# A change to a kernel

A Trainium2 kernel in raw Bass for eight cores. Each change is traced through the code before it is run; then its result is given, and at the end why.

## The inputs

From the reference program:

~~~python
kernel_name = 'mk_adj_resnorm_d2_adj_256_ad6de9'
~~~

The reference program's inputs, by name, type and shape, before any split over the cores:

~~~text
x: float32 [16, 1024, 256]
adj: float32 [16, 1024, 1024]
L0_gnn_W1: float32 [5, 256, 512]
L0_gnn_b1: float32 [5, 512]
L0_gnn_W2: float32 [5, 512, 256]
L0_gnn_b2: float32 [5, 256]
L0_gnn_fusion_w: float32 [5]
L1_gnn_w_se: float32 [3, 256]
L1_gnn_b_se: float32 [3]
L1_gnn_conv1_w: float32 [256, 256, 1]
L1_gnn_bn1_g: float32 [256]
L1_gnn_bn1_b: float32 [256]
L1_gnn_bn1_m: float32 [256]
L1_gnn_bn1_v: float32 [256]
L1_gnn_conv2_w: float32 [256, 256, 17]
L1_gnn_bn2_g: float32 [256]
L1_gnn_bn2_b: float32 [256]
L1_gnn_bn2_m: float32 [256]
L1_gnn_bn2_v: float32 [256]
L1_gnn_w_msg: float32 [256, 256]
L1_gnn_b_msg: float32 [256]
L1_gnn_w_ih: float32 [768, 512]
L1_gnn_b_ih: float32 [768]
L1_gnn_w_hh: float32 [768, 256]
L1_gnn_b_hh: float32 [768]
~~~

## The kernel

This version passes the check below. Parts that the changes do not touch are left out, as marked.

~~~python
from contextlib import ExitStack
import numpy as np
import concourse.bass as bass
from concourse import mybir
P = 128
NCORES = 8
NB, N, D = 16, 1024, 256
B = NB // NCORES
DC = D // P
NT = N // P
H2 = N // 2
DH = 512
# ... lines 13 to 17 left out
GP = 32
GR = B * GP
TAPS, PAD = 17, 8
NPAIR = (TAPS + 1) // 2
PQ = (N + 2 * PAD) // 4
HQ = PQ + 2
EPS = 1e-5
W3 = 3 * D
# ... lines 26 to 37 left out
    def sem(self, name):
        return self.ctx.enter_context(self.nc.semaphore(f"{self.tag}_{name}"))
class Region:
    def __init__(self, nc, start, size):
        self.nc, self.end, self.limit = nc, start, start + size
    def sb(self, name, shape, dt=F32):
        at = self.end
        self.end += -(-4 * int(np.prod(shape[1:])) // 32) * 32
        assert self.end <= self.limit, (name, self.end - self.limit)
        return self.nc.alloc_sbuf_tensor_at(name, shape, dt, offset=at)
class Shared:
    pass
def products(nc, out, pairs, start=True, stop=True):
    last = None
    steps = [(a, b) for ah, al, bh, bl in pairs for a, b in ((ah, bh), (ah, bl), (al, bh))]
    for k, (a, b) in enumerate(steps):
        last = nc.tensor.matmul(out, a, b, start=start and k == 0, stop=stop and k == len(steps) - 1)
    return last
def whole_program(nc, t):
    with ExitStack() as ctx:
        m = Space(nc, ctx, "f")
        TAP_BYTES = 4 * DC * NPAIR * D
        STREAM_BYTES = 4 * 2 * DC * 2 * PQ
        SLOTS = 3
        at = [-(-nc.sbuf_base // 32) * 32]
# ... lines 63 to 67 left out
        xhi = f.xhi = x_place.sb("xhi", [P, B, DC, N], F32R)
        xlo = f.xlo = x_place.sb("xlo", [P, B, DC, N], F32R)
# ... lines 70 to 72 left out
        f.ylo = pair_place.sb("ylo", [P, DC, B, N], F32R)
        w2_place = Region(nc, pair_place.end - 4 * DC * B * N, TAP_BYTES)
        f.even, f.odd = region(TAP_BYTES), region(TAP_BYTES)
        even = Region(nc, f.even.end, TAP_BYTES).sb("even", [P, DC, NPAIR, D])
        odd = Region(nc, f.odd.end, TAP_BYTES).sb("odd", [P, DC, NPAIR, D])
# ... lines 78 to 86 left out
        f.stream_hi = [region(STREAM_BYTES) for _k in range(SLOTS)]
        f.stream_lo = [region(STREAM_BYTES) for _k in range(SLOTS)]
# ... lines 89 to 91 left out
        f.sums = region(2 * 4 * DC * 2 * H2)
# ... lines 93 to 96 left out
        x1 = Region(nc, f.sums.end, 4 * B * NT * D).sb("x1", [P, B, NT, D])
# ... lines 98 to 106 left out
        A = g.sb("A", [GR, NG, GR])
# ... lines 108 to 110 left out
        wmax, wsum, wrec = [g.sb(n, [GR, 1]) for n in ("wmax", "wsum", "wrec")]
# ... lines 112 to 122 left out
        stats = g.sb("stats", [P, B, NT, 6])
        mv = g.sb("mv", [P, B, NT, 2])
        mark = g.sb("mark", [P, 1])
        veps, rstd, negmean, offset = [g.sb(n, [P, B, NT]) for n in ("veps", "rstd", "negmean", "offset")]
        f.spare = region(nc.sbuf_usable_end // 32 * 32 - at[0])
        ident = f.spare.sb("ident", [P, P])
        bn = f.spare.sb("bn", [P, 2, 4, DC])
        bnp = f.spare.sb("bnp", [P, 2, DC])
        scale = f.spare.sb("scale", [P, 2, DC])
        shift = f.spare.sb("shift", [P, 2, DC])
        minus_scale = f.spare.sb("minus_scale", [P, DC])
        half = f.half = f.spare.sb("half", [P, B * NT])
        pY = [m.bank(f"pY{k}") for k in range(4)]
        pT = [m.bank(f"pT{k}") for k in range(2)]
        pH = [m.bank(f"pH{k}") for k in range(2)]
# ... lines 138 to 142 left out
        w1l = [m.sem(f"w1_loaded{k}") for k in range(NG)]
        w2l = [m.sem(f"w2_loaded{k}") for k in range(NG)]
# ... lines 145 to 151 stand in the diff
        pw = m.sem("degree_powered")
        an = m.sem("adj_rows_normed")
# ... lines 154 to 168 left out
        x1r = m.sem("x1_ready")
# ... lines 170 to 192 left out
        ya = m.sem("y_added")
        yr = m.sem("y_ready")
        PS = (1, 0, 2)
        SUMS = [(c, j, 3 * a + max(0, k - 1)) for a, c in enumerate(PS) for k, j in enumerate((0, 3, 1, 2))]
        NS, ND = len(SUMS), 9
        ADDS = {0: (0,), 3: (1,), 1: (0, 1), 2: (0, 1)}
        START = {j: [(0, 0), (1, 1), (0, 3)] for j in (0, 1, 2)} | {3: [(1, 0), (0, 2), (1, 3)]}
        LAST_USE = [max(n for n, sm in enumerate(SUMS) if sm[2] == k) for k in range(ND)]
        OPS = [(n, odd, co) for n, sm in enumerate(SUMS) if n > 1 for odd in ADDS[sm[1]] for co in range(DC)]
        OPS_TO = [sum(o[0] <= n for o in OPS) for n in range(NS)]
        STREAM_AT = {LAST_USE[k - SLOTS] + 1: k for k in range(SLOTS, ND)}
        DW = PQ - 1
        PHASES = [((0,), range(4, 8)), ((1,), range(4, 8)), ((0, 1), range(1, 4)), ((0, 1), range(0, 1))]
        PHASE_TILES = [[(b, k) for b in bs for k in ks] for bs, ks in PHASES]
        TILES_TO = [sum(len(p) for p in PHASE_TILES[:n + 1]) for n in range(len(PHASES))]
# ... lines 208 to 214 stand in the diff
        def part_of(bank, e):
            bs, ks, _n = UNITS[e]
            return bank[:, 0:len(bs) * len(ks) * P].rearrange("p (b w) -> p b w", b=len(bs))
# ... lines 218 to 226 left out
        def bank_of(step, k):
            return pY[FILLS.index((step, k)) % 4]
        def x_bank(e, ci):
            return pY[ci] if e in (2, 4) else pT[ci]
        def h_bank(e, c):
# ... lines 232 to 238 stand in the diff
            @block.sync
            def _(sp):
                def load_x(e):
                    q, nh = e % 2, 1 - e // 2
                    sp.dma_start(x1[:, q, 4 * nh:4 * nh + 4, :], t["x"][q][:, 4 * nh:4 * nh + 4, :]).then_inc(x_ld[e], 16)
                sp.dma_start(x0T[:], t["l0_xT"]).then_inc(ld, 16)
# ... lines 245 to 251 left out
                for k in range(NG):
                    sp.dma_start(w2[k], t["l0_w2"][:, k]).then_inc(w2l[k], 16)
                    if k == 0:
                        sp.dma_start(b2[:], t["l0_b2"]).then_inc(b2l, 16)
                for e in range(1, 4):
                    load_x(e)
                for i in range(DC):
                    sp.dma_start(even[:, i, :, :], t["conv2_w"][:, i, 0::2, :]).then_inc(wl, 16)
# ... lines 260 to 271 stand in the diff
                nc.gpsimd.memset(ghalf[:, :], -0.5).then_inc(hset, 1)
                nc.gpsimd.memset(half[:, :], -0.5).then_inc(hset, 1)
                nc.gpsimd.memset(odd[:, :, NPAIR - 1, :], 0.0).then_inc(pads, 1)
# ... lines 275 to 277 left out
                def rstd_of(ph):
                    bs, ks = PHASES[ph]
                    at = (slice(None), slice(bs[0], bs[-1] + 1), slice(ks[0], ks[-1] + 1))
                    pool.wait_ge(vep, 2 * ph + 2)
                    h = half[:, 0:len(bs) * len(ks)].rearrange("p (b k) -> p b k", b=len(bs))
                    nc.gpsimd.tensor_tensor(rstd[at], veps[at], h, ALU.pow).then_inc(rst, 1)
                    pool.wait_ge(rst, 2 * ph + 1)
                    nc.gpsimd.tensor_tensor(offset[at], negmean[at], rstd[at], ALU.mult).then_inc(rst, 1)
# ... lines 286 to 334 left out
            def _(act):
# ... lines 336 to 355 left out
                def relu_h(e):
                    bs, cols = span(e)
                    at = slice((PAD + cols.start) // 4, (PAD + cols.stop) // 4)
                    for c in range(DC):
# ... lines 360 to 362 left out
                        nc.scalar.activation(h4[:, 2 * c + bs.start:2 * c + bs.stop, :, at],
                                             part_of(h_bank(e, c), e).rearrange("p b (w r) -> p b r w", r=4), ACT.Relu,
                                             scale=scale[:, 0, c:c + 1], bias=shift[:, 0, c:c + 1]).then_inc(hr, 1)
# ... lines 366 to 370 left out
                def relu_group(k):
                    bank = await_fill("H", k)
                    for e in range(HC):
                        ins = nc.scalar.activation(hT[:, k, e, :], bank[:, e * GR:(e + 1) * GR], ACT.Relu,
                                                   bias=b1[:, k, e:e + 1])
# ... lines 376 to 385 left out
                def high_d(k):
                    a = k % SLOTS
                    for i in range(DC):
# ... lines 389 to 391 left out
                            act.wait_ge(dr, k + 1)
# ... lines 393 to 400 stand in the diff
                                             scale=1.0 - 2 * n).then_inc(mr0, 1)
                (nodes_early, bias_s, hi_rows, exps, hi_msg, hi_A, weights_high, first_gate_weights,
                 nodes_late) = nodes_scalar(act)
                act.dma_start(ident[:], t["ident"]).then_inc(il, 16)
                act.dma_start(b1[:], t["l0_b1"]).then_inc(b1l, 16)
                act.wait_ge(wm, 1)
                nc.scalar.activation(wexp[:, :], fw, ACT.Exp, bias=wmax[:, :], accum_out=wsum[:, :]).then_inc(we, 1)
# ... lines 408 to 465 left out
            def _(v):
# ... lines 467 to 473 left out
                def norm(ph):
                    bs, ks = PHASES[ph]
                    at = (slice(None), slice(bs[0], bs[-1] + 1), slice(ks[0], ks[-1] + 1))
                    for b, k in PHASE_TILES[ph]:
                        nc.vector.bn_stats(stats[:, b, k, :], x1[:, b, k, :]).then_inc(bst, 1)
                    v.wait_ge(bst, TILES_TO[ph])
                    nc.vector.memset(mark[:, :], 0.0)
                    for b, k in PHASE_TILES[ph]:
                        nc.vector.bn_aggr(mv[:, b, k, :], stats[:, b, k, :]).then_inc(bag, 1)
                    v.wait_ge(bag, TILES_TO[ph])
                    nc.vector.tensor_scalar(veps[at], mv[at + (1,)], EPS, None, ALU.add).then_inc(vep, 1)
                    nc.vector.tensor_scalar(negmean[at], mv[at + (0,)], -1.0, None, ALU.mult).then_inc(vep, 1)
# ... lines 486 to 531 left out
                def stream(k):
# ... lines 533 to 542 left out
                    S = h4[:, :, 1::2, :] if c == 1 else Pt[:, :, :, :]
# ... lines 544 to 626 left out
                nc.vector.tensor_tensor(nadjT[:], bank_of("T", 0)[0:GR, 0:NG * GR].rearrange("p (g n) -> p g n", g=NG),
                                        all_groups(dinv), ALU.mult).then_inc(nt, 1)
# ... lines 629 to 710 left out
            def _(pe):
# ... lines 712 to 743 left out
                def bank_free(step, k):
                    fill = FILLS.index((step, k))
                    if fill >= 4:
                        await_read(*FILLS[fill - 4])
# ... lines 748 to 751 left out
                        ins = nc.tensor.transpose(bank_of("T", 0)[0:GR, k * GR:(k + 1) * GR], A[:, k, :], ident[0:GR, 0:GR])
# ... lines 753 to 773 left out
                        ins = nc.tensor.matmul(bank_of("S", k)[0:GR, 0:D], hT[:, k, e, :], w2[k][:, e, :],
                                               start=e == 0, stop=e == HC - 1)
# ... lines 776 to 783 left out
                def conv2(n):
# ... lines 785 to 791 left out
                    for ci in range(DC):
# ... lines 793 to 797 left out
                        for co in range(DC):
# ... lines 799 to 806 left out
                            ins = products(nc, pY[2 * (n % 2) + co][:, :].rearrange("p (b w) -> p b w", b=B), steps,
# ... lines 808 to 839 left out
def nodes_stage(nc, t, m, f):
# ... lines 841 to 846 stand in the diff
    wseh = f.spare.sb("wseh", [P, DC, SR], F32R)
    wsel = f.spare.sb("wsel", [P, DC, SR], F32R)
    wse = f.spare.sb("wse", [P, DC, SR])
# ... lines 850 to 894 stand in the diff
    wh = m.sem("n_weights_hi")
    wo = m.sem("n_weights_lo")
    bs = m.sem("n_biases_summed")
    hs = m.sem("n_constants_set")
    ch_r = m.sem("n_xcT_hi_ready")
    cl_r = m.sem("n_xcT_lo_ready")
# ... lines 901 to 909 left out
    mg_t = m.sem("n_msg_biased")
# ... lines 911 to 917 left out
    alo_r = m.sem("n_A_lo_ready")
# ... lines 919 to 945 stand in the diff
           + [(t["w_msg"][:, k, :], wmstg[:, k, :], wmh[:, k, :], wml[:, k, :]) for k in range(DC)]
# ... lines 947 to 949 left out
    def first(n):
        return n == 0
# ... lines 952 to 980 stand in the diff
            sp.dma_start(place, src).then_inc(wl[n], 16)
        def load_adj(b, n):
            h, k = divmod(n, NT)
# ... lines 984 to 1020 stand in the diff
                sp.dma_start(bmsg[:, k * D:(k + 1) * D], t["b_msg"]).then_inc(mb, 16)
            sp.wait_ge(f.taps_split, f.NS)
            for n in range(4):
                load_adj(0, n)
            sp.wait_ge(f.multiplied, DC * (f.NS - 1))
# ... lines 1026 to 1029 left out
            sp.wait_ge(f.multiplied, DC * f.NS)
            for n in range(NM + 2 * DC, NW):
# ... lines 1032 to 1044 stand in the diff
            pool.wait_ge(f.streams, f.ND)
            nc.gpsimd.memset(ss[:, :, :], 0.0).then_inc(hs, 1)
        def split_c(b, h):
            pool.wait_ge(ch_r, 2 * b + h + 1)
            at = slice(h * H2, (h + 1) * H2)
            nc.gpsimd.tensor_tensor(f.ylo[:, :, b, at], y[:, :, b, at], chi[:, h].bitcast(F32), ALU.subtract).then_inc(cl_r, 1)
        def low_A(b, n):
            pool.wait_ge(ah_r, STEPS * b + n + 1)
# ... lines 1053 to 1077 stand in the diff
            _s, place, hi, _l = WTS[n]
            act.wait_ge(wl[n], 16)
            nc.scalar.copy(hi, place).then_inc(wh, 1)
        def bias_s(b):
            if first(b):
# ... lines 1083 to 1107 left out
        def hi_A(b, n):
# ... lines 1109 to 1111 left out
            if n >= 3:
                act.wait_ge(av, STEPS * b + n - 2)
            elif not first(b):
                act.wait_ge(av, STEPS * b)
            nc.scalar.copy(Ahi[:, n % 3], E[:, n % 4]).then_inc(ah_r, 1)
        def hi_c(b, h):
            act.wait_ge(f.y_ready, DC * (b + 1))
# ... lines 1119 to 1148 stand in the diff
                    hi_A(b, n + 2)
                if first(b) and n in GATE_AT:
                    if GATE_AT[n] == NM + DC:
                        act.wait_ge(f.y_added, 2 * DC)
# ... lines 1153 to 1164 left out
                if n == STEPS - 1:
                    hi_n(b, 1)
                    if nxt:
                        exps(b + 1, 0)
# ... lines 1169 to 1176 stand in the diff
                exps(b + 1, 2)
        def early():
            for n in range(NM):
                weights_high(n)
# ... lines 1181 to 1189 stand in the diff
            _s, place, hi, lo = WTS[n]
            v.wait_ge(wh, n + 1)
            nc.vector.tensor_tensor(lo, place, hi.bitcast(F32), ALU.subtract).then_inc(wo, 1)
        def operands(b, h):
            sl = slice(h * H2, (h + 1) * H2)
            v.wait_ge(vh_r, 2 * b + h + 1)
            nc.vector.tensor_tensor(vlo[:, :], pP[h][0:LR, :], vhi[:, :], ALU.subtract).then_inc(vl_r, 1)
            nc.vector.tensor_scalar(vt[:, 0, :], vhi[:, :], rows[:, 0:1], rows[:, 2:3], ALU.mult, ALU.add).then_inc(vt_r, 1)
            nc.vector.tensor_scalar(vt[:, 1, :], vhi[:, :], rows[:, 3:4], rows[:, 5:6], ALU.mult, ALU.add).then_inc(vt_r, 1)
            v.wait_ge(vl_r, 2 * b + h + 1)
            v.wait_ge(vt_r, 4 * b + 2 * h + 2)
            if not first(b):
                v.wait_ge(d_m, 16 * b)
            nc.vector.scalar_tensor_tensor(Lr[:, sl], vlo[:, :], rows[:, 1:2], vt[:, 0, :], ALU.mult, ALU.add).then_inc(lr_r, 1)
            nc.vector.scalar_tensor_tensor(Rr[:, sl], vlo[:, :], rows[:, 4:5], vt[:, 1, :], ALU.mult, ALU.add).then_inc(lr_r, 1)
            v.wait_ge(lr_r, 4 * b + 2 * h + 2)
# ... lines 1206 to 1211 left out
        def low_msg(b, k):
            if first(b) and k == 0:
                v.wait_ge(mb, 32)
            if k < NT // 2:
                v.wait_ge(mg_m, 4 * b + k + 1)
                if not (first(b) and k < 2):
                    v.wait_ge(mg_l, 4 * b + k - 1)
                nc.vector.tensor_tensor(mt_[:, k % 2, :], pP[k % 2][:, :], bmsg[:, :], ALU.add).then_inc(mg_t, 1)
            if k:
                v.wait_ge(mg_h, 4 * b + k)
                low = msgl[:, 2 * k - 2:2 * k, :].rearrange("p a b -> p (a b)")
                high = msgh[:, 2 * k - 2:2 * k, :].rearrange("p a b -> p (a b)").bitcast(F32)
                nc.vector.scalar_tensor_tensor(low, mt_[:, (k - 1) % 2, :], 0.0, high,
                                               ALU.max, ALU.subtract).then_inc(mg_l, 1)
        def mask(b, n):
            v.wait_ge(e_r, STEPS * b + n + 1)
            v.wait_ge(al[n % 4], 64 * b + 16 * (n // 4) + 16)
            nc.vector.tensor_tensor(E[:, n % 4], E[:, n % 4], adj[:, n % 4], ALU.mult).then_inc(a_r, 1)
        def low_n(b, h):
# ... lines 1231 to 1283 stand in the diff
                    low_msg(b, n + 1)
# ... lines 1285 to 1310 stand in the diff
                mask(b + 1, 2)
        def early():
            for n in range(NM):
                weights_low(n)
# ... lines 1315 to 1327 stand in the diff
            if first(b):
                pe.wait_ge(wo, NM)
                pe.wait_ge(ld, 48)
            for h in range(2):
                sl = slice(h * H2, (h + 1) * H2)
# ... lines 1333 to 1341 left out
        def multiply_msg(b, pair):
# ... lines 1343 to 1346 left out
            for k in (2 * pair, 2 * pair + 1):
                ins = products(nc, pP[pair % 2][:, k % 2 * D:(k % 2 + 1) * D], [
# ... lines 1349 to 1359 left out
        def gather(b, n):
# ... lines 1361 to 1364 left out
            if k == 0 and not (first(b) and h == 0):
                pe.wait_ge(nl_r, 4 * b + 2 * h)
            a = n % 3
            for c in range(DC):
                cs = slice(c * P, (c + 1) * P)
# ... lines 1370 to 1417 stand in the diff
                    dist(b, 3)
                if n in (1, 2) and not first(b):
                    multiply_msg(b, n + 1)
                gather(b, n)
                if nxt and n == 11:
# ... lines 1423 to 1425 left out
            if nxt:
# ... lines 1427 to 1429 left out
                    multiply_msg(b + 1, pair)
# ... lines 1431 to 1446 stand in the diff
    geye = np.zeros((GR, NG, GR), np.float32)
    member = np.zeros((GR, NG), np.float32)
    for g, idx in enumerate(GROUPS):
        for q in range(B):
            rows = GP * q + np.array(idx)
# ... lines 1452 to 1468 left out
def layout(i, c):
    def parts(w):
        return np.ascontiguousarray(w.reshape(-1, P, w.shape[-1]).transpose(1, 0, 2))
    def rep(v, rows=P):
        return np.ascontiguousarray(np.broadcast_to(v, (rows,) + v.shape))
# ... lines 1474 to 1482 left out
    return {
# ... lines 1484 to 1489 left out
        "l0_w2": np.ascontiguousarray(i["L0_gnn_W2"].reshape(NG, HC, P, D).transpose(2, 0, 1, 3)),
        "l0_b1": np.ascontiguousarray(i["L0_gnn_b1"].reshape(NG, HC, P).transpose(2, 0, 1)),
        "l0_b2": rep(i["L0_gnn_b2"], GP),
        "conv1_w": parts(i["L1_gnn_conv1_w"][:, :, 0].T),
        "conv2_w": np.ascontiguousarray(i["L1_gnn_conv2_w"].transpose(1, 2, 0).reshape(DC, P, TAPS, D).transpose(1, 0, 2, 3)),
# ... lines 1495 to 1501 stand in the diff
    from concourse.bass_utils import run_bass_kernel_spmd
    inputs = {k: np.asarray(v) for k, v in inputs.items()}
    in_maps = []
    for core in range(NCORES):
# ... lines 1506 to 1516 left out
~~~

## The check

Each version is built for the chip and then run in the instruction-level simulator with its race detector on. The run must end, and the outputs must be finite and agree with the reference within bounds. A version can fail by a data race, a semaphore race, a deadlock, NaN or inf, wrong values, a read of memory that it has not written, or a refusal by the build. The simulator fills memory that was never written with NaN and refuses most reads of bytes that still belong to an earlier tile.

## Change 1, to the kernel above

~~~diff
--- before.py
+++ after.py
@@ -145,7 +145,6 @@
         b1l = m.sem("b1_loaded")
         b2l = m.sem("b2_loaded")
         wl = m.sem("taps_loaded")
-        x_st = m.sem("x1_stored")
         hset = m.sem("half_set")
         pads = m.sem("pads_zeroed")
         dve = m.sem("dve_chain")
@@ -208,7 +207,6 @@
         UNITS = [((0,), range(4, 8), 4), ((1,), range(4, 8), 8), ((0,), range(1, 4), 11), ((1,), range(1, 4), 14),
                  ((0, 1), range(0, 1), 16)]
         NU = len(UNITS)
-        X1_STORES = 16 * sum(len(u[0]) for u in UNITS)
         def span(e):
             bs, ks, _n = UNITS[e]
             return slice(bs[0], bs[-1] + 1), slice(ks[0] * P, (ks[-1] + 1) * P)
@@ -232,7 +230,7 @@
             return pY[2 + c] if e % 2 else pH[c]
         def all_groups(x):
             return x[:, :].unsqueeze(2).to_broadcast([GR, NG, GR])
-        f.NS, f.ND, f.pY, f.pT, f.pH = NS, ND, pY, pT, pH
+        f.NS, f.ND, f.pY, f.pT, f.pH, f.ident = NS, ND, pY, pT, pH, ident
         f.taps_split, f.multiplied, f.streams, f.y_added, f.y_ready = wo, c2, dr, ya, yr
         nodes_sync, nodes_gpsimd, nodes_scalar, nodes_vector, nodes_tensor = nodes_stage(nc, t, m, f)
         with nc.Block() as block:
@@ -260,12 +258,6 @@
                     sp.dma_start(odd[:, i, 0:TAPS // 2, :], t["conv2_w"][:, i, 1::2, :]).then_inc(wl, 16)
                 nodes_early, nodes_late = nodes_sync(sp)
                 nodes_early()
-                for bs, ks, ready in UNITS:
-                    sp.wait_ge(x1r, ready)
-                    for b in bs:
-                        at = slice(ks[0], ks[-1] + 1)
-                        sp.dma_start(t["x1"][b][:, at, :], x1[:, b, at, :]).then_inc(x_st, 16)
-                sp.wait_ge(x_st, X1_STORES)
                 nodes_late()
             @block.gpsimd
             def _(pool):
@@ -393,8 +385,6 @@
                         ch = slice(2 * i, 2 * i + 2)
                         nc.scalar.copy(Dhi[:, a, ch, :, 0:DW], Dt[:, a, ch, :, 0:DW]).then_inc(dh, 1)
                 def first_sums(n):
-                    if n == 0:
-                        act.wait_ge(x_st, X1_STORES)
                     for co in range(DC):
                         act.wait_ge(c2, DC * n + co + 1)
                         nc.scalar.activation(M0[:, co, n, :], pY[2 * (n % 2) + co][:, :], ACT.Copy,
@@ -841,6 +831,7 @@
     SR = 12
     LR = 16
     XK = 2 * DC
+    BT = NT // 2
     xhi, xlo, y, half = f.xhi, f.xlo, f.y, f.half
     wmh = f.spare.sb("wmh", [P, DC, D], F32R)
     wml = f.spare.sb("wml", [P, DC, D], F32R)
@@ -850,45 +841,52 @@
     bse = f.spare.sb("bse", [SR, 1])
     sel = f.spare.sb("sel", [SK, P])
     rows = f.spare.sb("rows", [LR, 6])
-    stats = f.spare.sb("n_stats", [P, 6])
-    mv = f.spare.sb("n_mv", [P, 2])
+    stats = f.spare.sb("n_stats", [P, BT, 6])
+    mv = f.spare.sb("n_mv", [P, BT, 2])
     mark = f.spare.sb("n_mark", [P, 1])
-    veps = f.spare.sb("n_veps", [P, 1])
-    rstd = f.spare.sb("n_rstd", [P, 1])
+    veps = f.spare.sb("n_veps", [P, BT])
+    rstd = f.spare.sb("n_rstd", [P, BT])
+    offset = f.spare.sb("n_offset", [P, BT])
+    gbias = f.spare.sb("gbias", [P, 2, 3 * DC])
+    rz_bias = f.spare.sb("rz_bias", [P, 2 * DC])
+    hid_bias = f.spare.sb("hid_bias", [P, DC])
     wmstg = Region(nc, f.spare.end, 2048).sb("wmstg", [P, DC, D])
     bmsg = f.spare.sb("bmsg", [P, 2 * D])
     msgh = f.even.sb("msgh", [P, NT, D], F32R)
     msgl = f.even.sb("msgl", [P, NT, D], F32R)
-    outt = f.even.sb("outt", [P, 2, D])
     mt_ = f.h.sb("mt", [P, 2, 2 * D])
+    ss_place = Region(nc, f.h.end, 2 * 4 * H2)
     ss = f.h.sb("ss", [SK, 2, H2])
+    outt = ss_place.sb("outt", [P, BT, D])
     vhi = f.h.sb("vhi", [LR, H2])
     vlo = f.h.sb("vlo", [LR, H2])
+    vt_place = Region(nc, f.h.end, 2 * 4 * H2)
     vt = f.h.sb("vt", [LR, 2, H2])
+    wsum = vt_place.sb("wsum", [P, DC, H2])
     Lr = f.p.sb("Lr", [LR, N], F32R)
     Rr = f.p.sb("Rr", [LR, N], F32R)
     adj = f.odd.sb("adj", [P, 4, H2])
     E = f.odd.sb("E", [P, 4, H2])
-    x1 = f.odd.sb("n_x1", [P, 2, D])
     Ahi = f.stream_lo[0].sb("Ahi", [P, 3, H2], F32R)
-    gn = f.stream_lo[0].sb("gn", [P, 2 * D])
+    z0 = f.stream_lo[0].sb("z0", [P, H2])
     Alo = f.stream_hi[0].sb("Alo", [P, 3, H2], F32R)
-    rz = f.stream_hi[0].sb("rz", [P, 2 * D])
+    z1 = f.stream_hi[0].sb("z1", [P, H2])
     stage_c = Region(nc, f.stream_lo[1].end, 2 * 4 * W3)
     mhi = f.stream_lo[1].sb("mhi", [P, 2, DC, H2], F32R)
     stage_a = Region(nc, f.stream_hi[1].end, 2 * 4 * W3)
     chi = f.stream_hi[1].sb("chi", [P, 2, DC, H2], F32R)
     stage_b = Region(nc, f.stream_hi[2].end, 2 * 4 * W3)
-    th = f.stream_hi[2].sb("th", [P, 2 * D])
-    n_arg, nn, old, new, res, upd = [f.stream_hi[2].sb(n, [P, D]) for n in ("n_arg", "nn", "old", "new", "res", "upd")]
+    rn = f.stream_hi[2].sb("rn", [P, DC, H2])
+    hid = f.stream_hi[2].sb("hid", [P, DC, H2])
     mlo = f.stream_lo[2].sb("mlo", [P, 2, DC, H2], F32R)
     places = [r.sb(f"wstg{k}", [P, W3])[:, :] for k, r in enumerate((stage_a, stage_a, stage_c, stage_c, stage_b, stage_b))]
     wihh = f.taps.sb("wihh", [P, XK, 3 * D], F32R)
     wihl = f.taps.sb("wihl", [P, XK, 3 * D], F32R)
     whhh = f.sums.sb("whhh", [P, DC, 3 * D], F32R)
     whhl = f.sums.sb("whhl", [P, DC, 3 * D], F32R)
-    gate_b = f.sums.sb("gate_b", [P, 4 * D])
-    pN, pRZ, pG, pP, pD = f.pY[0:2], f.pY[2], f.pY[3], f.pT, f.pH
+    xu = f.sums.sb("xu", [P, DC, H2])
+    pN, pG, pP, pD = f.pY[0:2], f.pY[2:4], f.pT, f.pH
+    zz = (z0, z1)
     ld = m.sem("n_constants_loaded")
     mb = m.sem("n_msg_bias_loaded")
     gb = m.sem("n_gate_biases_loaded")
@@ -919,27 +917,26 @@
     av = m.sem("n_A_multiplied")
     nh_r = m.sem("n_nmp_hi_ready")
     nl_r = m.sem("n_nmp_lo_ready")
-    x1l = [m.sem(f"n_x1_loaded{k}") for k in range(2)]
-    rz_m = m.sem("n_rz_multiplied")
-    gn_m = m.sem("n_n_multiplied")
-    rz_r = m.sem("n_rz_biased")
-    gn_r = m.sem("n_hidden_biased")
-    th_r = m.sem("n_rz_tanh")
-    tt1 = m.sem("n_r_hidden")
-    tt2 = m.sem("n_r_hidden_biased")
+    g_m = m.sem("n_gate_multiplied")
+    hid_r = m.sem("n_hidden_halved")
+    r_r = m.sem("n_r_tanh")
+    z_r = m.sem("n_z_tanh")
+    t_r = m.sem("n_r_hidden")
     na_r = m.sem("n_n_arg")
-    old_s = m.sem("n_old_scaled")
-    old_r = m.sem("n_old_ready")
-    new_r = m.sem("n_new_share_ready")
     n_r = m.sem("n_n_ready")
-    g_f = m.sem("n_update_ready")
-    g_r = m.sem("n_residual_ready")
+    x_r = m.sem("n_x_summed")
+    w_r = m.sem("n_x_plus_n")
+    u_r = m.sem("n_x_minus_n")
+    v_r = m.sem("n_z_share")
+    res_r = m.sem("n_residual_ready")
+    tp_m = m.sem("n_residual_transposed")
     g_s = m.sem("n_stats_ready")
     g_a = m.sem("n_mean_var_ready")
     g_v = m.sem("n_var_eps_ready")
     g_p = m.sem("n_rstd_ready")
+    g_o = m.sem("n_offset_ready")
     o_r = m.sem("n_out_ready")
-    o_st = [m.sem(f"n_out_stored{k}") for k in range(2)]
+    o_st = m.sem("n_out_stored")
     gate_weights = [(t["w_ih"][:, k, :], wihh[:, k, :], wihl[:, k, :]) for k in range(XK)]
     gate_weights[DC:DC] = [(t["w_hh"][:, k, :], whhh[:, k, :], whhl[:, k, :]) for k in range(DC)]
     WTS = ([(t["w_se"], wse[:], wseh[:], wsel[:])]
@@ -952,29 +949,16 @@
     STEPS = 2 * NT
     FIRST_GATE = range(NM, NM + DC)
     GATE_AT = {1: NM + 2, 2: NM + 3, 4: NM + 4, 5: NM + 5}
-    def is_last(b, k):
-        return b == B - 1 and k >= NT // 2
-    def gate_banks(b, k):
-        if is_last(b, k):
-            return (pRZ, f.pT[0])[k % 2][:, :], (pG, f.pT[1])[k % 2][:, D:2 * D], pD[k % 2][:, 0:D]
-        return pRZ[:, :], pG[:, D:2 * D], pG[:, 0:D]
-    def gate_bank_free(b, k):
-        return NT * b + k - (1 if is_last(b, k - 1) else 0)
-    def shares(eng, ops, b, k):
-        g = NT * b + k
-        eng.wait_ge(th_r, g + 1)
-        if g:
-            eng.wait_ge(g_r, g)
-        ops.tensor_scalar(old[:, :], th[:, D:2 * D], 0.5, 1.5, ALU.mult, ALU.add).then_inc(old_s, 1)
-        ops.tensor_scalar(new[:, :], th[:, D:2 * D], -0.5, 0.5, ALU.mult, ALU.add).then_inc(new_r, 1)
-        eng.wait_ge(x1l[k % 2], 64 * b + 16 * (k // 2) + 16)
-        eng.wait_ge(old_s, g + 1)
-        ops.tensor_tensor(old[:, :], old[:, :], x1[:, k % 2, :], ALU.mult).then_inc(old_r, 1)
-    def gate_tile(b, p, back=0):
-        k = p - back - NT // 2
-        return (b, k) if k >= 0 else (b - 1, k + NT)
-    def has_gates(gates, p):
-        return gates or p >= NT // 2
+    FILL = [("hid", 0), ("hid", 1), ("r", 0), ("r", 1), ("in", 0), ("in", 1), ("z", 0), ("z", 1)]
+    NF = len(FILL)
+    COLS = {"r": 0, "z": D, "hid": 2 * D, "in": 2 * D}
+    NBLK = 2 * B
+    def block_at(b, n):
+        g = 2 * b - 1 + n // NT
+        return g if g >= 0 else None
+    def half_of(g):
+        b, h = divmod(g, 2)
+        return b, h, slice(h * H2, (h + 1) * H2)
     def sync(sp):
         def stage(n):
             src, place, _h, _l = WTS[n]
@@ -984,37 +968,31 @@
             if not (first(b) and n < 4):
                 sp.wait_ge(a_r, STEPS * b + n - 3)
             sp.dma_start(adj[:, n % 4, :], t["adjT"][b][:, k, h * H2:(h + 1) * H2]).then_inc(al[n % 4], 16)
-        def load_x1(g_b, g_k):
-            if not (first(g_b) and g_k < 2):
-                sp.wait_ge(g_r, NT * g_b + g_k - 1)
-            sp.dma_start(x1[:, g_k % 2, :], t["x1"][g_b][:, g_k, :]).then_inc(x1l[g_k % 2], 16)
-        def store(g_b, g_k):
-            sp.wait_ge(o_r, NT * g_b + g_k + 1)
-            sp.dma_start(t["out"][g_b][:, g_k, :], outt[:, g_k % 2, :]).then_inc(o_st[g_k % 2], 16)
+        def store(g, half):
+            b, h, _sl = half_of(g)
+            at = slice(half * 2, half * 2 + 2)
+            sp.wait_ge(o_r, BT * g + 2 * half + 2)
+            sp.dma_start(t["out"][b][:, BT * h + 2 * half:BT * h + 2 * half + 2, :], outt[:, at, :]).then_inc(o_st, 16)
         def body(b):
-            gates, nxt = b > 0, b + 1 < B
+            nxt = b + 1 < B
             for n in range(STEPS):
-                p = n // 2
                 if first(b) and n < 3:
                     pass
                 elif n + 4 < STEPS:
                     load_adj(b, n + 4)
                 elif nxt:
                     load_adj(b + 1, n + 4 - STEPS)
-                if first(b) and n == 4:
-                    sp.wait_ge(f.y_added, 2 * DC)
-                    sp.dma_start(gate_b[:, 0:W3], t["b_ih"]).then_inc(gb, 16)
-                    sp.dma_start(gate_b[:, W3:4 * D], t["b_hh"][:, 2 * D:W3]).then_inc(gb, 16)
-                    sp.dma_start(gn[:, :], t["b_hh"][:, 0:2 * D]).then_inc(gb, 16)
-                if n % 2 == 0 and has_gates(gates, p):
-                    load_x1(*gate_tile(b, p))
-                if n % 2 == 1 and (gates or p >= NT // 2 + 2):
-                    store(*gate_tile(b, p, 2))
+                if n % NT == 7 and not first(b):
+                    g = block_at(b, n) - 1
+                    for half in range(2):
+                        store(g, half)
         def early():
             for n in range(NM):
                 stage(n)
             for dst, src in ((bse[:], t["b_se"]), (sel[:], t["sel"]), (rows[:], t["rows"])):
                 sp.dma_start(dst, src).then_inc(ld, 16)
+            sp.dma_start(gbias[:, 0, :], t["b_ih"]).then_inc(gb, 16)
+            sp.dma_start(gbias[:, 1, :], t["b_hh"]).then_inc(gb, 16)
         def late():
             sp.wait_ge(wo, NM)
             for k in range(2):
@@ -1032,13 +1010,10 @@
                 stage(n)
             for b in range(B):
                 body(b)
-            load_x1(B - 1, NT // 2)
-            for k in range(2, NT):
-                if NT // 2 < k + 2 < NT:
-                    load_x1(B - 1, k + 2)
-                store(B - 1, k)
-            for k in range(2):
-                sp.wait_ge(o_st[k], 16 * B * NT // 2)
+            for g in range(NBLK - 2, NBLK):
+                for half in range(2):
+                    store(g, half)
+            sp.wait_ge(o_st, 16 * 2 * NBLK)
         return early, late
     def gpsimd(pool):
         def early():
@@ -1053,25 +1028,21 @@
             a = n % 3
             nc.gpsimd.tensor_tensor(Alo[:, a], E[:, n % 4], Ahi[:, a].bitcast(F32),
                                     ALU.subtract).then_inc(alo_r, 1)
-        def rstd_of(g_b, g_k):
-            pool.wait_ge(g_v, NT * g_b + g_k + 1)
-            nc.gpsimd.tensor_tensor(rstd[:, :], veps[:, :], half[:, 0:1], ALU.pow).then_inc(g_p, 1)
+        def rstd_of(g):
+            pool.wait_ge(g_v, g + 1)
+            nc.gpsimd.tensor_tensor(rstd[:, :], veps[:, :], half[:, 0:BT], ALU.pow).then_inc(g_p, 1)
         def body(b):
-            gates, nxt = b > 0, b + 1 < B
             for n in range(STEPS):
-                p = n // 2
                 low_A(b, n)
                 if n in (7, 11):
                     split_c(b, n // 11)
-                if n % 2 == 1 and has_gates(gates, p - 1):
-                    rstd_of(*gate_tile(b, p, 1))
+                if n % NT == 5 and not first(b):
+                    rstd_of(block_at(b, n) - 1)
         def late():
             for b in range(B):
                 body(b)
-            for k in range(3, NT):
-                rstd_of(B - 1, k)
-                if k + 1 < NT:
-                    shares(pool, nc.gpsimd, B - 1, k + 1)
+            rstd_of(NBLK - 2)
+            rstd_of(NBLK - 1)
         return early, late
     def scalar(act):
         def weights_high(n):
@@ -1119,30 +1090,46 @@
             if first(b):
                 act.wait_ge(wo, NM + DC)
             else:
-                act.wait_ge(gn_m, 2 * (NT * (b - 1) + NT // 2 * (h + 1)))
+                act.wait_ge(g_m, NF * (2 * (b - 1) + h + 1))
             nc.scalar.copy(chi[:, h], y[:, :, b, h * H2:(h + 1) * H2]).then_inc(ch_r, 1)
         def hi_n(b, h):
             act.wait_ge(av, 16 * b + 8 * h + 8)
             if not first(b):
-                act.wait_ge(gn_m, 2 * (NT * (b - 1) + NT // 2 * (h + 1)))
+                act.wait_ge(g_m, NF * (2 * (b - 1) + h + 1))
             for c in range(DC):
                 nc.scalar.copy(mhi[:, h, c, :], pN[c][:, :]).then_inc(nh_r, 1)
-        def tanh_rz(g_b, g_k):
-            g = NT * g_b + g_k
-            act.wait_ge(rz_r, g + 1)
-            if not (first(g_b) and g_k == 0):
-                act.wait_ge(new_r, g)
-            nc.scalar.activation(th[:, :], rz[:, :], ACT.Tanh, scale=0.5).then_inc(th_r, 1)
-        def tanh_n(g_b, g_k):
-            g = NT * g_b + g_k
-            act.wait_ge(na_r, g + 1)
-            if not (first(g_b) and g_k == 0):
-                act.wait_ge(g_f, g)
-            nc.scalar.activation(nn[:, :], n_arg[:, :], ACT.Tanh).then_inc(n_r, 1)
+        def halve_hidden(g, c):
+            act.wait_ge(g_m, NF * g + c + 1)
+            if first(g) and c == 0:
+                act.wait_ge(bs, 2)
+            if g:
+                act.wait_ge(t_r, 2 * g)
+            nc.scalar.activation(hid[:, c, :], pG[c][:, :], ACT.Identity, scale=0.5, bias=hid_bias[:, c:c + 1]).then_inc(hid_r, 1)
+        def tanh_r(g, c):
+            act.wait_ge(g_m, NF * g + 2 + c + 1)
+            if g:
+                act.wait_ge(u_r, g)
+            nc.scalar.activation(rn[:, c, :], pG[c][:, :], ACT.Tanh, scale=0.5, bias=rz_bias[:, c:c + 1]).then_inc(r_r, 1)
+        def tanh_n(g, c):
+            act.wait_ge(na_r, 2 * g + c + 1)
+            nc.scalar.activation(rn[:, c, :], rn[:, c, :], ACT.Tanh, bias=gbias[:, 0, 2 * DC + c:2 * DC + c + 1]).then_inc(n_r, 1)
+        def tanh_z(g, c):
+            act.wait_ge(g_m, NF * g + 6 + c + 1)
+            if g:
+                act.wait_ge(v_r, 2 * (g - 1) + c + 1)
+            nc.scalar.activation(zz[c][:, :], pG[c][:, :], ACT.Tanh, scale=0.5, bias=rz_bias[:, DC + c:DC + c + 1]).then_inc(z_r, 1)
+        gate_part = {"hid": halve_hidden, "r": tanh_r, "in": tanh_n, "z": tanh_z}
+        def norm(g):
+            act.wait_ge(g_o, g + 1)
+            if g:
+                act.wait_ge(o_st, 16 * 2 * g)
+            for k in range(BT):
+                nc.scalar.activation(outt[:, k, :], pP[k // 2][:, k % 2 * D:(k % 2 + 1) * D], ACT.Identity,
+                                     scale=rstd[:, k:k + 1], bias=offset[:, k:k + 1]).then_inc(o_r, 1)
         def body(b):
-            gates, nxt = b > 0, b + 1 < B
+            nxt = b + 1 < B
             for n in range(STEPS):
-                p = n // 2
+                g = block_at(b, n)
                 if n + 3 < STEPS:
                     exps(b, n + 3)
                 if n + 2 < STEPS:
@@ -1169,8 +1156,11 @@
                         exps(b + 1, 1)
                         hi_msg(b + 1, 0)
                         hi_A(b + 1, 0)
-                if has_gates(gates, p):
-                    (tanh_n if n % 2 else tanh_rz)(*gate_tile(b, p))
+                if g is not None:
+                    kind, c = FILL[n % NT]
+                    gate_part[kind](g, c)
+                if n % NT == 6 and not first(b):
+                    norm(g - 1)
             if nxt:
                 hi_msg(b + 1, 1)
                 hi_A(b + 1, 1)
@@ -1181,9 +1171,11 @@
         def late():
             for b in range(B):
                 body(b)
-            for k in range(4, NT):
-                tanh_rz(B - 1, k)
-                tanh_n(B - 1, k)
+            for i, (kind, c) in enumerate(FILL):
+                gate_part[kind](NBLK - 1, c)
+                if i == 4:
+                    norm(NBLK - 2)
+            norm(NBLK - 1)
         return early, bias_s, hi_rows, exps, hi_msg, hi_A, weights_high, FIRST_GATE, late
     def vector(v):
         def weights_low(n):
@@ -1231,53 +1223,69 @@
             for c in range(DC):
                 v.wait_ge(nh_r, 4 * b + 2 * h + c + 1)
                 nc.vector.tensor_tensor(mlo[:, h, c, :], pN[c][:, :], mhi[:, h, c, :].bitcast(F32), ALU.subtract).then_inc(nl_r, 1)
-        def bias_rz(g_b, g_k):
-            g = NT * g_b + g_k
-            v.wait_ge(rz_m, g + 1)
-            if not (first(g_b) and g_k == 0):
-                v.wait_ge(th_r, g)
-            nc.vector.tensor_tensor(rz[:, :], gate_banks(g_b, g_k)[0], gate_b[:, 0:2 * D], ALU.add).then_inc(rz_r, 1)
-        def arg_n(g_b, g_k):
-            g = NT * g_b + g_k
-            _rz, hidden, inputs = gate_banks(g_b, g_k)
-            v.wait_ge(gn_m, 2 * g + (1 if is_last(g_b, g_k) else 2))
-            nc.vector.tensor_tensor(gn[:, 0:D], hidden, gate_b[:, 3 * D:4 * D], ALU.add).then_inc(gn_r, 1)
-            v.wait_ge(gn_r, g + 1)
-            v.wait_ge(th_r, g + 1)
-            nc.vector.scalar_tensor_tensor(gn[:, 0:D], th[:, 0:D], 1.0, gn[:, 0:D], ALU.add, ALU.mult).then_inc(tt1, 1)
-            v.wait_ge(tt1, g + 1)
-            nc.vector.scalar_tensor_tensor(gn[:, 0:D], gn[:, 0:D], 0.5, gate_b[:, 2 * D:3 * D], ALU.mult, ALU.add).then_inc(tt2, 1)
-            v.wait_ge(gn_m, 2 * g + 2)
-            v.wait_ge(tt2, g + 1)
-            nc.vector.tensor_tensor(n_arg[:, :], inputs, gn[:, 0:D], ALU.add).then_inc(na_r, 1)
-        def update(g_b, g_k):
-            g = NT * g_b + g_k
-            if not is_last(g_b, g_k):
-                shares(v, nc.vector, g_b, g_k)
-            v.wait_ge(n_r, g + 1)
-            v.wait_ge(new_r, g + 1)
-            nc.vector.tensor_tensor(upd[:, :], new[:, :], nn[:, :], ALU.mult).then_inc(g_f, 1)
-            v.wait_ge(old_r, g + 1)
-            v.wait_ge(g_f, g + 1)
-            nc.vector.tensor_tensor(res[:, :], upd[:, :], old[:, :], ALU.add).then_inc(g_r, 1)
-            v.wait_ge(g_r, g + 1)
-            nc.vector.bn_stats(stats[:, :], res[:, :]).then_inc(g_s, 1)
-            v.wait_ge(g_s, g + 1)
+        def gate_biases():
+            v.wait_ge(gb, 32)
+            nc.vector.tensor_tensor(rz_bias[:, :], gbias[:, 0, 0:2 * DC], gbias[:, 1, 0:2 * DC], ALU.add).then_inc(bs, 1)
+            nc.vector.tensor_scalar(hid_bias[:, :], gbias[:, 1, 2 * DC:3 * DC], 0.5, None, ALU.mult)
+            v.wait_ge(bs, 1)
+            nc.vector.tensor_scalar(rz_bias[:, :], rz_bias[:, :], 0.5, None, ALU.mult).then_inc(bs, 1)
+        def sum_x(g):
+            b, _h, sl = half_of(g)
+            if g:
+                v.wait_ge(res_r, 2 * g)
+            nc.vector.tensor_tensor(xu[:, :, :], xhi[:, b, :, sl].bitcast(F32), xlo[:, b, :, sl].bitcast(F32),
+                                    ALU.add).then_inc(x_r, 1)
+        def r_times_hidden(g, c):
+            v.wait_ge(r_r, 2 * g + c + 1)
+            v.wait_ge(hid_r, 2 * g + c + 1)
+            nc.vector.scalar_tensor_tensor(rn[:, c, :], rn[:, c, :], 1.0, hid[:, c, :], ALU.add, ALU.mult).then_inc(t_r, 1)
+        def arg_n(g, c):
+            v.wait_ge(g_m, NF * g + 4 + c + 1)
+            v.wait_ge(t_r, 2 * g + c + 1)
+            nc.vector.tensor_tensor(rn[:, c, :], pG[c][:, :], rn[:, c, :], ALU.add).then_inc(na_r, 1)
+        def mix(g):
+            v.wait_ge(n_r, 2 * g + 2)
+            v.wait_ge(x_r, g + 1)
+            if g:
+                v.wait_ge(tp_m, 2 * g)
+            nc.vector.tensor_tensor(wsum[:, :, :], xu[:, :, :], rn[:, :, :], ALU.add).then_inc(w_r, 1)
+            v.wait_ge(w_r, g + 1)
+            nc.vector.tensor_tensor(xu[:, :, :], xu[:, :, :], rn[:, :, :], ALU.subtract).then_inc(u_r, 1)
+        def update(g, c):
+            v.wait_ge(z_r, 2 * g + c + 1)
+            v.wait_ge(u_r, g + 1)
+            nc.vector.scalar_tensor_tensor(xu[:, c, :], zz[c][:, :], 1.0, xu[:, c, :], ALU.add, ALU.mult).then_inc(v_r, 1)
+            v.wait_ge(v_r, 2 * g + c + 1)
+            nc.vector.scalar_tensor_tensor(wsum[:, c, :], xu[:, c, :], 0.5, wsum[:, c, :], ALU.mult, ALU.add).then_inc(res_r, 1)
+        def statistics(g):
+            for k in range(BT):
+                v.wait_ge(tp_m, 2 * g + k // 2 + 1)
+                nc.vector.bn_stats(stats[:, k, :], pP[k // 2][:, k % 2 * D:(k % 2 + 1) * D]).then_inc(g_s, 1)
+            v.wait_ge(g_s, BT * g + BT)
             nc.vector.memset(mark[:, :], 0.0)
-            nc.vector.bn_aggr(mv[:, :], stats[:, :]).then_inc(g_a, 1)
-            v.wait_ge(g_a, g + 1)
-            nc.vector.tensor_scalar(veps[:, :], mv[:, 1:2], EPS, None, ALU.add).then_inc(g_v, 1)
-        def norm(g_b, g_k):
-            g = 8 * g_b + g_k
+            for k in range(BT):
+                nc.vector.bn_aggr(mv[:, k, :], stats[:, k, :]).then_inc(g_a, 1)
+            v.wait_ge(g_a, BT * g + BT)
+            nc.vector.tensor_scalar(veps[:, :], mv[:, :, 1], EPS, None, ALU.add).then_inc(g_v, 1)
+        def mean_offset(g):
             v.wait_ge(g_p, g + 1)
-            if not (first(g_b) and g_k < 2):
-                v.wait_ge(o_st[g_k % 2], 64 * g_b + 16 * (g_k // 2))
-            nc.vector.tensor_scalar(outt[:, g_k % 2, :], res[:, :], mv[:, 0:1], rstd[:, :],
-                                    ALU.subtract, ALU.mult).then_inc(o_r, 1)
+            nc.vector.scalar_tensor_tensor(offset[:, :], mv[:, :, 0], -1.0, rstd[:, :], ALU.mult, ALU.mult).then_inc(g_o, 1)
+        def gate_step(g, i):
+            kind, c = FILL[i]
+            if i == 0:
+                sum_x(g)
+            if kind == "r":
+                r_times_hidden(g, c)
+            if kind == "in":
+                arg_n(g, c)
+            if i == 6:
+                mix(g)
+            if kind == "z":
+                update(g, c)
         def body(b, last_sums):
-            gates, nxt = b > 0, b + 1 < B
+            nxt = b + 1 < B
             for n in range(STEPS):
-                p = n // 2
+                g = block_at(b, n)
                 if n + 3 < STEPS:
                     mask(b, n + 3)
                 if n in (1, 2, 3) and not first(b):
@@ -1285,26 +1293,26 @@
                 if first(b):
                     last_sums(n)
                 if first(b) and n == 7:
-                    v.wait_ge(gb, 48)
-                    nc.vector.tensor_tensor(gate_b[:, 0:2 * D], gate_b[:, 0:2 * D], gn[:, :], ALU.add).then_inc(bs, 1)
-                    v.wait_ge(bs, 1)
+                    gate_biases()
                 if first(b) and n in GATE_AT:
                     weights_low(GATE_AT[n])
                 if nxt and n == 12:
                     square_s(b + 1)
                 if nxt and n in (13, 14):
                     operands(b + 1, n - 13)
-                if has_gates(gates, p - 1):
-                    (norm if n % 2 else update)(*gate_tile(b, p, 1))
                 if n == NT - 1:
                     low_n(b, 0)
-                if has_gates(gates, p):
-                    if n == STEPS - 1:
-                        low_n(b, 1)
-                        if nxt:
-                            low_msg(b + 1, 0)
-                            mask(b + 1, 0)
-                    (arg_n if n % 2 else bias_rz)(*gate_tile(b, p))
+                if n == STEPS - 1:
+                    low_n(b, 1)
+                    if nxt:
+                        low_msg(b + 1, 0)
+                        mask(b + 1, 0)
+                if g is not None:
+                    gate_step(g, n % NT)
+                if n % NT == 4 and not first(b):
+                    statistics(g - 1)
+                if n % NT == 5 and not first(b):
+                    mean_offset(g - 1)
             if nxt:
                 low_msg(b + 1, 1)
                 mask(b + 1, 1)
@@ -1315,13 +1323,14 @@
         def late(last_sums):
             for b in range(B):
                 body(b, last_sums)
-            update(B - 1, 3)
-            for k in range(4, NT):
-                bias_rz(B - 1, k)
-                norm(B - 1, k - 1)
-                arg_n(B - 1, k)
-                update(B - 1, k)
-            norm(B - 1, NT - 1)
+            for i in range(NF):
+                gate_step(NBLK - 1, i)
+                if i == 2:
+                    statistics(NBLK - 2)
+                if i == 3:
+                    mean_offset(NBLK - 2)
+            statistics(NBLK - 1)
+            mean_offset(NBLK - 1)
         return early, square_s, operands, low_msg, mask, weights_low, FIRST_GATE, late
     def tensor(pe):
         def multiply_s(b):
@@ -1370,48 +1379,58 @@
                 ins = products(nc, pN[c][:, :], [(msgh[:, k, cs], msgl[:, k, cs], Ahi[:, a], Alo[:, a])],
                                start=k == 0, stop=k == NT - 1)
             ins.then_inc(av, 1)
-        def operands(g_b, g_k):
-            h, k = divmod(g_k, NT // 2)
-            cs, ns = slice(k * P, (k + 1) * P), slice(g_k * P, (g_k + 1) * P)
-            return ([(xhi[:, g_b, c, ns], xlo[:, g_b, c, ns]) for c in range(DC)],
-                    [(chi[:, h, c, cs], f.ylo[:, c, g_b, ns]) for c in range(DC)]
-                    + [(mhi[:, h, c, cs], mlo[:, h, c, cs]) for c in range(DC)])
-        def gate_rz(g_b, g_k):
-            h, k = divmod(g_k, NT // 2)
-            xs, xin = operands(g_b, g_k)
-            cols = slice(0, 2 * D)
-            bank = gate_banks(g_b, g_k)[0]
-            if first(g_b) and g_k == 0:
+        def bank_free(g, kind, c):
+            if kind == "hid" and g:
+                pe.wait_ge(z_r, 2 * (g - 1) + c + 1)
+            if kind == "r":
+                pe.wait_ge(hid_r, 2 * g + c + 1)
+            if kind == "in":
+                pe.wait_ge(r_r, 2 * g + c + 1)
+            if kind == "z":
+                pe.wait_ge(na_r, 2 * g + c + 1)
+        def gate(g, i):
+            b, h, sl = half_of(g)
+            kind, c = FILL[i]
+            cs = slice(COLS[kind] + c * P, COLS[kind] + (c + 1) * P)
+            if first(g) and i == 0:
                 pe.wait_ge(wo, NW)
-            if not (first(g_b) and g_k == 0):
-                pe.wait_ge(rz_r, gate_bank_free(g_b, g_k))
-            parts = ([(a, l, whhh[:, c, cols], whhl[:, c, cols]) for c, (a, l) in enumerate(xs)]
-                     + [(a, l, wihh[:, c, cols], wihl[:, c, cols]) for c, (a, l) in enumerate(xin)])
-            products(nc, bank, parts[:DC], stop=False)
-            if k == 0:
-                pe.wait_ge(cl_r, 2 * g_b + h + 1)
-            products(nc, bank, parts[DC:2 * DC], start=False, stop=False)
-            if k == 0:
-                pe.wait_ge(nl_r, 4 * g_b + 2 * h + 2)
-            products(nc, bank, parts[2 * DC:], start=False).then_inc(rz_m, 1)
-        def gate_n(g_b, g_k):
-            xs, xin = operands(g_b, g_k)
-            cols = slice(2 * D, 3 * D)
-            if not (first(g_b) and g_k == 0):
-                pe.wait_ge(na_r, gate_bank_free(g_b, g_k))
-            _rz, hidden, inputs = gate_banks(g_b, g_k)
-            products(nc, hidden, [(a, l, whhh[:, c, cols], whhl[:, c, cols])
-                                            for c, (a, l) in enumerate(xs)]).then_inc(gn_m, 1)
-            products(nc, inputs, [(a, l, wihh[:, c, cols], wihl[:, c, cols])
-                                        for c, (a, l) in enumerate(xin)]).then_inc(gn_m, 1)
+            bank_free(g, kind, c)
+            xs = [(whhh[:, k, cs], whhl[:, k, cs], xhi[:, b, k, sl], xlo[:, b, k, sl]) for k in range(DC)]
+            conv = [(wihh[:, k, cs], wihl[:, k, cs], chi[:, h, k, :], f.ylo[:, k, b, sl]) for k in range(DC)]
+            nmp = [(wihh[:, DC + k, cs], wihl[:, DC + k, cs], mhi[:, h, k, :], mlo[:, h, k, :]) for k in range(DC)]
+            if kind == "hid":
+                products(nc, pG[c][:, :], xs).then_inc(g_m, 1)
+                return
+            if kind != "in":
+                products(nc, pG[c][:, :], xs, stop=False)
+            if i == 2:
+                pe.wait_ge(cl_r, 2 * b + h + 1)
+            products(nc, pG[c][:, :], conv, start=kind == "in", stop=False)
+            if i == 2:
+                pe.wait_ge(nl_r, 4 * b + 2 * h + 2)
+            products(nc, pG[c][:, :], nmp, start=False).then_inc(g_m, 1)
+        def transpose_out(g):
+            pe.wait_ge(res_r, 2 * g + 2)
+            if g:
+                pe.wait_ge(o_r, BT * g)
+            for k in range(BT):
+                for c in range(DC):
+                    ins = nc.tensor.transpose(pP[k // 2][:, k % 2 * D + c * P:k % 2 * D + (c + 1) * P],
+                                              wsum[:, c, k * P:(k + 1) * P], f.ident[:, :])
+                if k % 2:
+                    ins.then_inc(tp_m, 1)
         def body(b):
-            gates, nxt = b > 0, b + 1 < B
+            nxt = b + 1 < B
             for n in range(STEPS):
-                p = n // 2
+                g = block_at(b, n)
                 if n and n + 3 < STEPS:
                     dist(b, n + 3)
-                if has_gates(gates, p):
-                    (gate_n if n % 2 else gate_rz)(*gate_tile(b, p))
+                if g is not None:
+                    gate(g, n % NT)
+                if n % NT == 4 and not first(b):
+                    if n == 4:
+                        pe.wait_ge(mg_t, 4 * b + 4)
+                    transpose_out(g - 1)
                 if n == 0:
                     if not first(b):
                         dist(b, 2)
@@ -1431,16 +1450,17 @@
         def late():
             for b in range(B):
                 body(b)
-            for k in range(4, NT):
-                gate_rz(B - 1, k)
-                gate_n(B - 1, k)
+            for i in range(NF):
+                gate(NBLK - 1, i)
+                if i == 2:
+                    transpose_out(NBLK - 2)
+            transpose_out(NBLK - 1)
         return multiply_s, multiply_rows, dist, multiply_msg, late
     return sync, gpsimd, scalar, vector, tensor
 INPUTS = ["x", "adjT", "l0_xT", "l0_small", "ident", "l0_w1", "l0_b1",
           "l0_w2", "l0_b2", "conv1_w", "conv2_w", "bn", "w_ih", "w_hh", "w_msg", "w_se", "b_se", "sel",
           "rows", "b_ih", "b_hh", "b_msg"]
 def build(nc, t):
-    t["x1"] = nc.dram_tensor("x1_scratch", (B, P, NT, D), F32, kind="Internal").ap()
     whole_program(nc, t)
 def constants():
     gmask = np.zeros((GR, NG, GR), np.float32)
@@ -1495,7 +1515,8 @@
         "bn": np.ascontiguousarray(bn.transpose(3, 0, 1, 2)),
         "w_ih": parts(i["L1_gnn_w_ih"].T), "w_hh": parts(i["L1_gnn_w_hh"].T), "w_msg": parts(i["L1_gnn_w_msg"].T),
         "w_se": parts(w_se), "b_se": b_se.reshape(-1, 1),
-        "b_ih": rep(i["L1_gnn_b_ih"]), "b_hh": rep(i["L1_gnn_b_hh"]), "b_msg": rep(i["L1_gnn_b_msg"]),
+        "b_ih": np.ascontiguousarray(i["L1_gnn_b_ih"].reshape(-1, P).T),
+        "b_hh": np.ascontiguousarray(i["L1_gnn_b_hh"].reshape(-1, P).T), "b_msg": rep(i["L1_gnn_b_msg"]),
     }
 def kernel(**inputs):
     import concourse.bacc as bacc
~~~

### Trace

1. The hunks in order.
 - `x_st`, `X1_STORES`, the x1 stores and the wait in `first_sums` go. `f.ident` is exported.
 - `BT` = 4. The statistics tensors widen to 4 columns. New in `f.spare`: `offset`, `gbias`, `rz_bias`, `hid_bias`.
 - `outt` overlays `ss`, `wsum` overlays `vt`. New are `z0`, `z1`, `rn`, `hid`, `xu`. `pG` becomes `pY[2:4]`.
 - Semaphores are replaced by `g_m`, `hid_r`, `r_r`, `z_r`, `t_r`, `x_r`, `w_r`, `u_r`, `v_r`, `res_r`, `tp_m`, `g_o` and a single `o_st`.
 - Gates run feature-major in blocks of 512 nodes, and all five engine bodies follow. The DRAM scratch goes; `b_ih` and `b_hh` become [128, 6].

2. Loop schedule. `block_at(0, n)` is None for n < 8, then 0. `block_at(1, n)` is 1, then 2. The tail runs block 3, and `NBLK` = 4. Each block has eight fills, so `g_m` ends at 32.

3. Space.
 - `f.sums` holds 16384 bytes: 6144 + 6144 + `xu` 4096 = 16384, an exact fit.
 - A stream region is 4·2·2·2·260 = 8320 bytes. `Ahi` 6144 + `z0` 2048 = 8192 fits, and `rn` + `hid` = 8192 fits.
 - `outt` is 4·256·4 = 4096 bytes, equal to `ss`. `wsum` is 2·512·4 = 4096, equal to `vt`.
 - `f.spare` grows by 64 (stats) + 32 (offset) + 64 + 32 + 32 = 224 bytes. Its total cannot be formed from the printed lines.

4. Does `wsum` overwrite a live `vt`? The last `vt` use is `operands(1, 1)` at b=0, n=14, which ends in `v.wait_ge(lr_r, 4 * b + 2 * h + 2)`. `gate_step(0, 6)` calls `mix(0)` after that in the same vector trip. Does `outt` hit `ss`? `ss` is last rebuilt for batch 1 around b=0, n=12; `norm(0)` runs at b=1, n=6, behind `g_o`. Both close.

5. Does removing the `x_st` wait expose x1 to M0? The DMA reader is gone. The first M0 write waits on `c2`. Conv2 covers both batches over all nodes and needs the hidden values derived from x1. The exact waits are in omitted lines; the printed ones show no new reader.

6. PE bank turns on `pG[c]`.
 - hid waits `z_r` 2(g-1)+c+1, r waits `hid_r`, in waits `r_r`, z waits `na_r`.
 - Each is the increment of the bank's last reader. For g=0, c=1: `hid_r` 2, `r_r` 2, `na_r` 2. For g=3, hid c=1 needs `z_r` 6.
 - `kind == "in"` starts its own group with `conv`. The others start with `xs`, and of them `r` and `z` continue. Outputs are [128, 512], one bank each. Operands are a 128-column weight and 512 moving columns, both on 128 partitions.

7. Input reuse. `gate` at i=2 waits `cl_r` 1, 2, 3, 4 and `nl_r` 2, 4, 6, 8 for the four blocks. `split_c` at n=7 and 11, and `low_n` at n=7 and 15, precede them. `hi_c(1, 1)` and `hi_n(1, 1)` wait `g_m` 16, which block 1 gives at b=1, n=7. No cycle appears.

8. Arithmetic.
 - `hid` = 0.5(h + b), and (tanh + 1)·hid = r·(h + b). Biases sit in columns 0-1 (r), 2-3 (z), 4-5 (n), matching `rz_bias` and `2 * DC + c`.
 - The result is x + n + 0.5(tanh z + 1)(x - n). The old code gave (1 + z)x + (1 - z)n. These are equal.

9. `hid_bias` has no increment. The third instruction's `bs` increment follows it on VectorE, whose queue the Trainium skill calls strict FIFO, with the next op held until the pipe empties; the scalar engine waits for `bs` 2. Could the scalar read `gbias` before its DMA? Vector waits for `gb` 32 before `bs`. Closed.

10. Working tensors. `sum_x(g)` waits `res_r` 2g. `tanh_r` waits `u_r` g before overwriting `rn`. `tanh_z` waits `v_r`. `halve_hidden` waits `t_r` 2g. `mix(g)` waits `tp_m` 2g. In `update`, both in-place writes are separated by `v_r`.

11. Transposes into `pP`.
 - At b=1, n=4 PE waits `mg_t` 8; `low_msg(1, 3)` at vector n=2 supplies it, so both message banks have been read. `transpose_out(1)` at n=12 waits `o_r` 4 from `norm(0)` at n=6.
 - Input, identity and output are fp32. VectorE starts bank 0 after the first `tp_m`, while PE writes bank 1. ScalarE reads only after `g_o`, behind the statistics. No bank pair is unordered.

12. Output chain.
 - `g_v` goes to the pool, then `g_p`, `g_o`, `norm`. `half[:, 0:BT]` lies inside its 16 columns.
 - `norm(1)` waits `o_st` 32, from the stores at b=1, n=7. `norm(2)` waits 64, from n=15, and `norm(3)` waits 96. Later stores need the later `o_r`, so no other increment can meet those waits. The final 128 = 8 stores × 16.
 - Tile 4h + k matches the token slice.

13. Tail order. PE transposes block 2 at i=2, vector takes statistics at i=2 and the offset at i=3, scalar normalises at i=4. Each waits on something earlier, so it closes.

14. Names of the new tensors. `Region.sb` passes its string straight to `nc.alloc_sbuf_tensor_at(name, shape, dt, offset=at)`, with no tag, unlike `sem`, which prepends `self.tag`.
 - The main program already makes `g.sb(n, [GR, 1]) for n in ("wmax", "wsum", "wrec")`. The new line is `vt_place.sb("wsum", [P, DC, H2])`, on the same `nc`: the same name with another shape and address.
 - The node stage renames tensors that would collide: `n_stats`, `n_mv`, `n_mark`, `n_veps`, `n_rstd`, the old `n_x1`, and the new `n_offset`. Non-colliding ones such as `rows`, `sel` and `adj` stay bare. So the code treats allocation names as unique, and `wsum` is the one collision visible here.
 - Can distinct Python variables save it? They hold separate handles, but the name given to the allocator is identical. The Trainium skill does not say what the allocator does with a repeated name. The renaming in the code points to a refusal at allocation, before any instruction runs.

15. Weighing. Ordering, arithmetic, banks and the computed spaces all close. The riskiest access otherwise is `wsum` over `vt`, closed by the `lr_r` wait. The remaining fault is the repeated allocation name `wsum`, which would be met first, during the build. The forecast is a refusal by the build, with real doubt because the allocator might tolerate the repetition.

Verdict before the run: the build refuses it (chance of passing: 42 in 100).

### Result

The version passed the check. It also gave the right result on a Trainium2 chip.

## Why change 1 passed

A near version failed with a data race:

~~~text
RaceCondition: Single-core race (core 0)
WRITE(xu_165) without proper synchronization with prior op READ(xu_165) which is DVE instruction #287, but this WRITE is only synchronized with DVE instructions through #286.
Prior Instruction I-1662 : DVE TensorScalarPtr wait:S[f_n_z_share]>=4 out=[dt.float32@wsum_141_set+512:[[1024, 128], [1, 512]]] in=[dt.float32@xu_165_set+512:[[1024, 128], [1, 512]], 0.5, dt.float32@wsum_141_set+512:[[1024, 128], [1, 512]]] op0=AluOpType.mult reverse0=False op1=AluOpType.add reverse1=False apply_transpose=False is_tensor_scalar_addr=False is_scalar_tensor_tensor=True is_tensor_tensor_scan=False negate_second_output=False  update:S[f_n_residual_ready]++1
[cut]
~~~

From that version to this one:

~~~diff
--- before.py
+++ after.py
@@ -1233,5 +1233,5 @@
             b, _h, sl = half_of(g)
             if g:
-                v.wait_ge(v_r, 2 * g)
+                v.wait_ge(res_r, 2 * g)
             nc.vector.tensor_tensor(xu[:, :, :], xhi[:, b, :, sl].bitcast(F32), xlo[:, b, :, sl].bitcast(F32),
                                     ALU.add).then_inc(x_r, 1)
~~~

The tightest reuse is `xu`. `update(g, c)` reads `xu[:, c, :]` in its last instruction, whose only increment is `res_r`, and the next block's `sum_x` rewrites all of `xu`. Here `v.wait_ge(res_r, 2 * g)` makes that write follow both readers, two increments per block.

The near version waited on `v_r` at `2 * g`. `v_r` is raised by the earlier in-place multiply, so it says nothing about the reader behind it. The message names that pair: the prior op waits `S[f_n_z_share]>=4`, reads `xu_165` at offset 512 and updates `f_n_residual_ready`. The value 4 is 2·1 + 1 + 1, so g = 1, c = 1. The WRITE was covered only through #286, the reader being #287. Its text is cut, so its id is not printed, but the next write of `xu` in the code's order is `sum_x(2)`, whose `v_r` wait is also 4 and whose wait is the only line that differs.

The deciding rule comes from the message: on VectorE the detector wants a semaphore for this write after read, queue order being insufficient. The VectorE skill page says the next op does not start until the pipe empties, yet denies that this makes a read after write safe; it does not settle the reverse pair. Whether the near version harms a chip is not run.

The trace in hindsight. Step 14 went wrong. It quoted `vt_place.sb("wsum", [P, DC, H2])` beside the first stage's `"wsum"` and took a repeated name for a refusal, inferring uniqueness from the `n_` prefixes. Its remark that `wsum` is the one collision visible in the printed lines holds; names in the omitted lines could not be compared. The message prints `wsum_141_set` and `xu_165_set`, so the names of these tensors from `alloc_sbuf_tensor_at` carry a number; that was not visible beforehand, and the step should have stayed an open question.

Step 9 leaned on strict FIFO and the pipe hold for `hid_bias`, which has no increment. The pass accepts it, and the message's wording, "synchronized with DVE instructions through #286", shows that the detector lets an increment cover the earlier instructions of that queue. The skill's warning about the DRAIN concerns a reader on the same engine with no semaphore between; here the reader is on ScalarE, behind `bs` 2.

Step 10 stated the right wait, `res_r` 2g, without saying that `v_r` would miss the last reader. Step 15 then ranked `wsum` over `vt` as the riskiest access, and its false forecast of a refusal rests on step 14 alone.

To carry over. When a VectorE buffer is rewritten for the next block, check that the write is ordered after its last reader, as the wait on `res_r` does here, and not only after an earlier in-place write of the same buffer.
